# A change to a kernel

A Trainium2 kernel in raw Bass. Each change is traced through the code before it is run; then its result is given, and at the end why.

## The inputs

The reference program's inputs, by name, type and shape:

~~~text
L0_attn_x: float32 [1, 2048, 128]
L0_attn_Wqkv: float32 [128, 384]
L0_attn_Wproj: float32 [128, 128]
L0_ffn_Wqkv: float32 [6, 128, 3072]
L0_ffn_q_scale: float32 [6, 64]
L0_ffn_k_scale: float32 [6, 64]
L0_ffn_Wo: float32 [6, 1024, 128]
L0_ffn_ln_g: float32 [6, 128]
L0_ffn_ln_b: float32 [6, 128]
L0_ffn_W1: float32 [6, 128, 682]
L0_ffn_b1: float32 [6, 682]
L0_ffn_W2: float32 [6, 341, 128]
L0_ffn_b2: float32 [6, 128]
~~~

## The kernel

This version passes the check below. Parts that the changes do not touch are left out, as marked.

~~~python
from contextlib import ExitStack
import concourse.bass as bass
from concourse import mybir
F32 = mybir.dt.float32
BF16 = mybir.dt.bfloat16
I32 = mybir.dt.int32
ALU = mybir.AluOpType
ACT = mybir.ActivationFunctionType
AX_X = mybir.AxisListType.X
P = 128
TILE = 128
WINDOW = 32
DH = 64
PAIRS = 8
HALVES = 2
PPH = PAIRS // HALVES
HEADS_PER_HALF = 2 * PPH
BANK = 512
DEPTH = 6
HIDDEN = 341
HCH = [(0, 128), (128, 128), (256, HIDDEN - 256)]
QK_SCALE = 8.0
EPS = 1e-5
NEWTON = 3
ROOT_STEPS = 3 + 3 * NEWTON
def bass_macaron(nc, x_t, w_qkv, w_o, w_1, w_2, vecs, qk_scales, trig, rebase, mask, ident, causal,
                 a_wqkv, a_wproj, out_t):
    T = x_t.shape[1]
    TILES = T // TILE
    CHUNKS = T // BANK
    ctx = ExitStack()
    with ctx:
        def sb(name, shape, dt=F32):
            return ctx.enter_context(nc.sbuf_tensor(name, shape, dt))
        def sem(name):
            return ctx.enter_context(nc.semaphore(name))
        banks = [ctx.enter_context(nc.psum_tensor(f"bank{i}", [P, BANK], F32)) for i in range(8)]
        proj = banks[0:2]
        tran = banks[2:4]
        score = banks[4:6]
        outp = banks[6:8]
        wqkv = sb("wqkv", [P, 3 * PAIRS * P])
        wo = sb("wo", [P, PAIRS, P])
        w1 = sb("w1", [P, 2 * HIDDEN])
        w2 = sb("w2", [P, 3, P])
        vec = sb("vec", [P, 9])
        qks = sb("qks", [P, 4, DH])
        trig_sb = sb("trig_sb", [P, 4, TILES, DH])
        tab = sb("tab", [P, 4, TILES, DH])
        reb = sb("reb", [P, 1])
        maskb = sb("maskb", [P, 2, P], BF16)
        identb = sb("identb", [P, P], BF16)
        identf = sb("identf", [P, P])
        causalb = sb("causalb", [P, P], BF16)
        mean_w = sb("mean_w", [P, P])
        awqkv = sb("awqkv", [P, 3 * P])
        awproj = sb("awproj", [P, P])
        xm = sb("xm", [P, T])
        xT = sb("xT", [P, T])
        xA = sb("xA", [P, T + 1])
        xB = sb("xB", [P, T + 1])
        xq = sb("xq", [P, TILE])
        xv = sb("xv", [P, TILE])
        raw = sb("raw", [P, 2 * HALVES, BANK])
        sq = sb("sq", [P, HALVES, BANK])
        ssq = sb("ssq", [P, 2 * HALVES, HEADS_PER_HALF])
        root_s = sb("root_s", [P, 2 * HALVES * HEADS_PER_HALF])
        root_t = sb("root_t", [P, 2 * HALVES * HEADS_PER_HALF])
        rnorm = sb("rnorm", [P, 2 * HALVES, HEADS_PER_HALF])
        sinp = sb("sinp", [P, 2 * HALVES, BANK])
        qk = sb("qk", [P, 2 * HALVES, BANK])
        qz = sb("qz", [P, PAIRS, 4, 2, WINDOW])
        kT = sb("kT", [P, PAIRS, WINDOW + TILE])
        pb = sb("pb", [P, HALVES, BANK])
        mx = sb("mx", [P, HALVES, HEADS_PER_HALF])
        sm = sb("sm", [P, HALVES, HEADS_PER_HALF])
        rinv = sb("rinv", [P, HALVES, HEADS_PER_HALF])
        pT = sb("pT", [P, HALVES, PPH, P])
        v_area = sb("v_area", [P, 2 * HALVES, BANK])
        vt = v_area[:, 0:HALVES, :]
        vs = v_area[:, HALVES:, :]
        oT = sb("oT", [P, PAIRS, TILE])
        xc, xsq = raw[:, 0:2, :], raw[:, 2:4, :]
        xh, xn = sinp[:, 0:2, :], sinp[:, 2:4, :]
        rstd = sb("rstd", [P, BANK // P])
        ffn_area = sb("ffn_area", [P, 6, BANK])
        gate = ffn_area[:, 0:3, :]
        hid = ffn_area[:, 3:6, :]
        ld_const = sem("ld_const")
        ld_qkv, ld_o, ld_ffn, ld_scales = sem("ld_qkv"), sem("ld_o"), sem("ld_ffn"), sem("ld_scales")
        pe_tq, pe_tk, pe_tp = sem("pe_tq"), sem("pe_tk"), sem("pe_tp")
        pe_qk, pe_v, pe_s, pe_o, pe_y = (sem(s) for s in ("pe_qk", "pe_v", "pe_s", "pe_o", "pe_y"))
        act_qz, act_kt, act_pt = sem("act_qz"), sem("act_kt"), sem("act_pt")
        act_raw, act_sq, act_v, act_exp, act_o = (sem(s) for s in ("act_raw", "act_sq", "act_v", "act_exp", "act_o"))
        act_xq, act_xv = sem("act_xq"), sem("act_xv")
        dve_ssq, dve_cos, dve_rope, dve_halo = (sem(s) for s in ("dve_ssq", "dve_cos", "dve_rope", "dve_halo"))
        dve_max, dve_sub, dve_sum, dve_rinv, dve_y = (
            sem(s) for s in ("dve_max", "dve_sub", "dve_sum", "dve_rinv", "dve_y"))
        pool_sin, pool_qk, pool_pn, dve_xb = (sem(s) for s in ("pool_sin", "pool_qk", "pool_pn", "dve_xb"))
        pool_tab, pool_init, pool_vz = sem("pool_tab"), sem("pool_init"), sem("pool_vz")
        pool_held, dve_zero, dve_masks = sem("pool_held"), sem("dve_zero"), sem("dve_masks")
        root_done, f_root, n_root = sem("root_done"), sem("f_root"), sem("n_root")
        v_moved = [sem(f"v_moved{h}") for h in range(HALVES)]
        v_carried = sem("v_carried")
        f_mean, f_xc, f_sq, f_var, f_spread, f_xh, f_xn = (
            sem(s) for s in ("f_mean", "f_xc", "f_sq", "f_var", "f_spread", "f_xh", "f_xn"))
        f_gate, f_up, f_gelu, f_hid, f_down, f_x, f_shift = (
            sem(s) for s in ("f_gate", "f_up", "f_gelu", "f_hid", "f_down", "f_x", "f_shift"))
        n_mean, n_xc, n_sq, n_var, n_spread, n_x, n_shift = (
            sem(s) for s in ("n_mean", "n_xc", "n_sq", "n_var", "n_spread", "n_x", "n_shift"))
        h_x = sem("h_x")
        c_proj, c_evac, c_s, c_max, c_neg, c_exp, c_inv, c_t, c_pt, c_o, c_on, c_ot, c_otc, c_y, c_x = (
            sem(s) for s in ("c_proj", "c_evac", "c_s", "c_max", "c_neg", "c_exp", "c_inv", "c_t", "c_pt",
                             "c_o", "c_on", "c_ot", "c_otc", "c_y", "c_x"))
        out_done = sem("out_done")
        def heads(ap):
            return ap.rearrange("p (h d) -> p h d", d=DH)
        def per_head(ap):
            return ap.unsqueeze(2).broadcast_to([P, HEADS_PER_HALF, DH])
        def over_heads(ap, n=DH):
            return ap.unsqueeze(1).broadcast_to([P, HEADS_PER_HALF, n])
        def tile_steps(eng, step):
            step(0, None, None)
            step(1, 0, None)
            step(2, 1, 0)
            with eng.Fori(3, TILES) as a:
                step(a, a - 1, a - 2)
            step(None, TILES - 1, TILES - 2)
            step(None, None, TILES - 1)
        def glob(layer, t):
            return None if t is None else layer * TILES + t
        def tile_of(buf, t):
            return buf[:, t * TILE:(t + 1) * TILE] if isinstance(t, int) else buf[:, bass.ds(t * TILE, TILE)]
        CNT = CHUNKS
        def pe_attention(pe, L):
            def step(a, b, c):
                na, nb, nq = glob(L, a), glob(L, b), glob(L, c)
                if b is not None:
                    for h in range(HALVES):
                        pe.wait_ge(pool_qk, nb * 4 + (h + 1) + 1)
                        pe.wait_ge(act_kt, nb * 2 + 1)
                        if c is not None:
                            pe.wait_ge(act_pt, nq * 2 + 1)
                        for j in range(PPH):
                            last = nc.tensor.transpose(tran[h][:, j * P:(j + 1) * P],
                                                       qk[:, h, j * P:(j + 1) * P], identf[:, :])
                        last.then_inc(pe_tq, 1)
                if a is not None:
                    pe.wait_ge(act_xq, na + 2)
                    pe.wait_ge(act_sq, na * 4 + 1)
                    if c is not None:
                        pe.wait_ge(act_v, nq * 2 + 1)
                        pe.wait_ge(dve_y, nq + 1)
                    for h in range(HALVES):
                        nc.tensor.matmul(proj[h][:, :], xq[:, :], wqkv[:, h * BANK:(h + 1) * BANK],
                                         start=True, stop=True).then_inc(pe_qk, 1)
                if b is not None:
                    for h in range(HALVES):
                        pe.wait_ge(pool_qk, nb * 4 + (h + 3) + 1)
                        pe.wait_ge(act_qz, nb * 2 + (h + 1) + 1)
                        for j in range(PPH):
                            last = nc.tensor.transpose(tran[h][:, j * P:(j + 1) * P],
                                                       qk[:, 2 + h, j * P:(j + 1) * P], identf[:, :])
                        last.then_inc(pe_tk, 1)
                if a is not None:
                    for h in range(HALVES):
                        pe.wait_ge(act_sq, na * 4 + (h + 1) + 1)
                        nc.tensor.matmul(proj[h][:, :], xq[:, :],
                                         wqkv[:, PAIRS * P + h * BANK:PAIRS * P + (h + 1) * BANK],
                                         start=True, stop=True).then_inc(pe_qk, 1)
                if c is not None:
                    pe.wait_ge(act_xv, nq + 2)
                    for h in range(HALVES):
                        if a is not None:
                            pe.wait_ge(act_sq, na * 4 + (h + 3) + 1)
                        elif b is not None:
                            pe.wait_ge(act_sq, nb * 4 + 4 + 1)
                        if a is None:
                            pe.wait_ge(dve_y, nq + 1)
                            pe.wait_ge(act_v, nq * 2 + 1)
                        nc.tensor.matmul(proj[h][:, :], xv[:, :],
                                         wqkv[:, 2 * PAIRS * P + h * BANK:2 * PAIRS * P + (h + 1) * BANK],
                                         start=True, stop=True).then_inc(pe_v, 1)
                    for h in range(HALVES):
                        pe.wait_ge(pool_pn, nq * 2 + (h + 1) + 1)
                        if b is not None:
                            pe.wait_ge(act_kt, nb * 2 + (h + 1) + 1)
                        else:
                            pe.wait_ge(act_pt, nq * 2 + 1)
                        for j in range(PPH):
                            last = nc.tensor.transpose(tran[h][:, j * P:(j + 1) * P],
                                                       pb[:, h, j * P:(j + 1) * P], identf[:, :])
                        last.then_inc(pe_tp, 1)
                if b is not None:
                    first = 0 if (isinstance(b, int) and b == 0) else 1
                    pe.wait_ge(dve_halo, nb + 2)
                    pe.wait_ge(dve_sub, nb * 2 + 1)
                    if c is not None:
                        pe.wait_ge(act_o, nq * 2 + 1)
                    for h in range(HALVES):
                        pe.wait_ge(act_kt, nb * 2 + (h + 1) + 1)
                        nc.tensor.matmul(score[h][:, :].rearrange("p (j k) -> p j k", k=P), identb[:, :],
                                         maskb[:, first, :].unsqueeze(1).broadcast_to([P, PPH, P]),
                                         start=True, stop=False, skip_group_check=True)
                        for j in range(PPH):
                            for w in range(4):
                                u, wl = divmod(w, 2)
                                pr = h * PPH + j
                                last = nc.tensor.matmul(
                                    score[h][64 * wl:64 * wl + 64, j * P + u * 64:j * P + u * 64 + 64],
                                    qz[:, pr, w, :, :].rearrange("p a q -> p (a q)"),
                                    kT[:, pr, WINDOW * w:WINDOW * w + 64],
                                    start=False, stop=(j == PPH - 1 and w == 3), skip_group_check=True)
                        last.then_inc(pe_s, 1)
                if c is not None:
                    for h in range(HALVES):
                        dst = (outp, score)[h]
                        pe.wait_ge(act_pt, nq * 2 + (h + 1) + 1)
                        pe.wait_ge(act_v, nq * 2 + (h + 1) + 1)
                        pe.wait_ge(v_moved[h], (nq + 1) * 16)
                        if isinstance(c, int) and c == 0:
                            pe.wait_ge(pool_vz, L + 2)
                        else:
                            pe.wait_ge(v_carried, (L * (TILES - 1) + c) * 16)
                        pe.wait_ge(act_o, nq * 2 + 1)
                        if h == 1:
                            pe.wait_ge(dve_sub, (nq + (2 if b is not None else 1)) * 2 + 1)
                        for j in range(PPH):
                            for w in (0, 2, 1, 3):
                                u, wl = divmod(w, 2)
                                src = vt if wl else vs
                                last = nc.tensor.matmul(
                                    dst[u][:, (j * 2 + wl) * 64:(j * 2 + wl) * 64 + 64],
                                    src[64 * u:64 * u + 64, h, j * P:(j + 1) * P],
                                    pT[64 * u:64 * u + 64, h, j, 64 * wl:64 * wl + 64],
                                    start=True, stop=True, skip_group_check=True)
                        last.then_inc(pe_o, 1)
                    for h in range(HALVES):
                        pe.wait_ge(act_o, nq * 2 + (h + 1) + 1)
                        for j in range(PPH):
                            pr = h * PPH + j
                            last = nc.tensor.matmul(proj[0][:, 0:TILE], wo[:, pr, :], oT[:, pr, :],
                                                    start=(pr == 0), stop=(pr == PAIRS - 1))
                    last.then_inc(pe_y, 1)
            pe.wait_ge(ld_qkv, (L + 1) * 16)
            pe.wait_ge(ld_o, (L + 1) * 16)
            tile_steps(pe, step)
        def variance(squares):
            for m in range(BANK // P):
                last = nc.tensor.matmul(proj[0][:, m:m + 1], squares[:, m * P:(m + 1) * P], mean_w[:, 0:1],
                                        start=True, stop=True, skip_group_check=True)
            return last
        def spread_roots():
            for m in range(BANK // P):
                last = nc.tensor.matmul(proj[0][:, m * P:(m + 1) * P], rstd[:, m:m + 1].broadcast_to([P, P]),
                                        identf[:, :], start=True, stop=True, skip_group_check=True)
            return last
        def pe_ffn(pe, L):
            def mean(j):
                if j == 0:
                    pe.wait_ge(dve_y, (L + 1) * TILES + 1)
                    pe.wait_ge(dve_xb, (L + 1) * TILES + 1)
                else:
                    pe.wait_ge(f_xh, L * CNT + j + 1)
                nc.tensor.matmul(proj[0][:, :], mean_w[:, :], xB[:, j * BANK:(j + 1) * BANK],
                                 start=True, stop=True).then_inc(f_mean, 1)
            def var(j):
                pe.wait_ge(f_sq, L * CNT + j + 2)
                variance(xsq[:, j % 2, :]).then_inc(f_var, 1)
            def spread(j):
                pe.wait_ge(f_root, (L * CNT + j + 1) * ROOT_STEPS + 1)
                spread_roots().then_inc(f_spread, 1)
            def up(j, k):
                off, n = HCH[k]
                pe.wait_ge(f_xn, L * CNT + j + 2)
                pe_bank = banks[2 + 2 * k], banks[3 + 2 * k]
                if j > 0:
                    pe.wait_ge(f_hid, (L * CNT + j - 1) * 3 + k + 2)
                nc.tensor.matmul(pe_bank[1][0:n, :], w1[:, HIDDEN + off:HIDDEN + off + n], xn[:, j % 2, :],
                                 start=True, stop=True).then_inc(f_gate, 1)
                nc.tensor.matmul(pe_bank[0][0:n, :], w1[:, off:off + n], xn[:, j % 2, :],
                                 start=True, stop=True).then_inc(f_up, 1)
            def down(j):
                pe.wait_ge(f_x, L * CNT + j + 1)
                for k, (off, n) in enumerate(HCH):
                    pe.wait_ge(f_hid, (L * CNT + j) * 3 + k + 2)
                    last = nc.tensor.matmul(proj[1][:, :], w2[0:n, k, :], hid[0:n, k, :],
                                            start=(k == 0), stop=(k == 2))
                last.then_inc(f_down, 1)
            pe.wait_ge(ld_ffn, (L + 1) * 64)
            mean(0)
            var(0)
            spread(0)
# ... lines 294 to 304 left out
        def act_attention(act, L):
            def step(a, b, c):
                na, nb, nq = glob(L, a), glob(L, b), glob(L, c)
                def parts(kind):
                    for e in (2 * kind, 2 * kind + 1):
                        act.wait_ge(pe_qk, na * 4 + (e + 1) + 1)
                        act.wait_ge(pool_sin, na * 4 + 1)
                        act.wait_ge(dve_cos, na * 4 + 1)
                        nc.scalar.activation(raw[:, e, :], proj[e % 2][:, :], ACT.Copy).then_inc(act_raw, 1)
                        act.wait_ge(dve_ssq, na * 4 + max(0, e - 1) + 1)
                        nc.scalar.activation(sq[:, e % 2, :], proj[e % 2][:, :], ACT.Square).then_inc(act_sq, 1)
                if a is not None:
                    act.wait_ge(pe_qk, na * 4 + 1)
                    nc.scalar.activation(xq[:, :], tile_of(xA, a), ACT.Copy).then_inc(act_xq, 1)
                if c is not None:
                    act.wait_ge(pe_v, nq * 2 + 1)
                    nc.scalar.activation(xv[:, :], tile_of(xA, c), ACT.Copy).then_inc(act_xv, 1)
                if b is not None:
                    for h in range(HALVES):
                        act.wait_ge(pe_tq, nb * 2 + (h + 1) + 1)
                        act.wait_ge(pe_s, nb * 2 + 1)
                        for e in range(2):
                            last = nc.scalar.activation(
                                qz[64 * e:64 * e + 64, h * PPH:(h + 1) * PPH, :, e, :],
                                tran[h][64 * e:64 * e + 64, :].rearrange("p (j w q) -> p j w q", w=4, q=WINDOW),
                                ACT.Copy)
                        last.then_inc(act_qz, 1)
                if a is not None:
                    parts(0)
                if b is not None:
                    act.wait_ge(dve_halo, nb + 2)
                    for h in range(HALVES):
                        act.wait_ge(pe_tk, nb * 2 + (h + 1) + 1)
                        nc.scalar.activation(kT[:, h * PPH:(h + 1) * PPH, WINDOW:],
                                             tran[h][:, :].rearrange("p (j t) -> p j t", t=TILE),
                                             ACT.Copy).then_inc(act_kt, 1)
                if a is not None:
                    parts(1)
                if c is not None:
                    act.wait_ge(pe_o, nq * 2 + 1)
                    if not (isinstance(c, int) and c == 0):
                        act.wait_ge(v_carried, (L * (TILES - 1) + c) * 16)
                    for h in range(HALVES):
                        act.wait_ge(pe_v, nq * 2 + (h + 1) + 1)
                        nc.scalar.activation(vt[:, h, :], proj[h][:, :], ACT.Copy).then_inc(act_v, 1)
                    for h in range(HALVES):
                        act.wait_ge(pe_tp, nq * 2 + (h + 1) + 1)
                        nc.scalar.activation(pT[:, h, :, :].rearrange("p j q -> p (j q)"), tran[h][:, :],
                                             ACT.Copy).then_inc(act_pt, 1)
                if b is not None:
                    for h in range(HALVES):
                        act.wait_ge(dve_sub, nb * 2 + (h + 1) + 1)
                        nc.scalar.activation(pb[:, h, :], pb[:, h, :], ACT.Exp, scale=QK_SCALE)\
                            .then_inc(act_exp, 1)
                if c is not None:
                    act.wait_ge(pe_y, nq + 1)
                    for h in range(HALVES):
                        src = (outp, score)[h]
                        act.wait_ge(pe_o, nq * 2 + (h + 1) + 1)
                        for e in range(2):
                            for u in range(2):
                                last = nc.scalar.activation(
                                    oT[64 * e:64 * e + 64, h * PPH:(h + 1) * PPH, 64 * u:64 * u + 64]
                                    .rearrange("p j (w q) -> p j w q", q=WINDOW),
                                    src[u][64 * e:64 * e + 64, :]
                                    .rearrange("p (j w e q) -> p j w e q", w=2, e=2, q=WINDOW)[:, :, :, e, :],
                                    ACT.Copy)
                        last.then_inc(act_o, 1)
            act.wait_ge(f_shift, L * CNT + 1)
            tile_steps(act, step)
        def act_ffn(act, L):
            act.wait_ge(ld_ffn, (L + 1) * 64)
            def square(j):
                act.wait_ge(f_xc, L * CNT + j + 2)
                if j >= 2:
                    act.wait_ge(f_var, L * CNT + j - 1 + 1)
                nc.scalar.activation(xsq[:, j % 2, :], xc[:, j % 2, :], ACT.Square).then_inc(f_sq, 1)
            square(0)
            for j in range(CHUNKS):
                if j + 1 < CHUNKS:
                    square(j + 1)
                for k, (off, n) in enumerate(HCH):
                    act.wait_ge(f_gate, (L * CNT + j) * 3 + k + 2)
                    if j > 0:
                        act.wait_ge(f_hid, (L * CNT + j - 1) * 3 + k + 2)
                    nc.scalar.activation(gate[0:n, k, :], banks[3 + 2 * k][0:n, :], ACT.Gelu,
                                         bias=vec[0:n, 6 + k:7 + k]).then_inc(f_gelu, 1)
        def shift(dst, src, start, n):
            if isinstance(start, int):
                now, later = slice(start, start + n), slice(start + 1, start + 1 + n)
            else:
                now, later = bass.ds(start, n), bass.ds(start + 1, n)
            nc.vector.tensor_copy(dst[0:64, now], src[0:64, now])
            return nc.vector.tensor_copy(dst[64:P, later], src[64:P, now])
        def inverse_root(dve, src, floor, floor_op, y, done, base):
            w = src.shape[1]
            s_, t_ = root_s[:, 0:w], root_t[:, 0:w]
            nc.vector.tensor_scalar(s_, src, floor, None, floor_op).then_inc(done, 1)
            dve.wait_ge(done, base + 1)
            nc.vector.tensor_scalar(t_.bitcast(I32), s_.bitcast(I32), 1, None, ALU.arith_shift_right)\
                .then_inc(done, 1)
            dve.wait_ge(done, base + 2)
            nc.vector.tensor_scalar(y.bitcast(I32), t_.bitcast(I32), -1.0, float(0x5f3759df), ALU.mult, ALU.add)\
                .then_inc(done, 1)
            for i in range(NEWTON):
                dve.wait_ge(done, base + 3 + 3 * i)
                nc.vector.tensor_tensor(t_, y, y, ALU.mult).then_inc(done, 1)
                dve.wait_ge(done, base + 4 + 3 * i)
                nc.vector.scalar_tensor_tensor(t_, t_, -0.5, s_, ALU.mult, ALU.mult).then_inc(done, 1)
                dve.wait_ge(done, base + 5 + 3 * i)
                nc.vector.scalar_tensor_tensor(y, t_, 1.5, y, ALU.add, ALU.mult).then_inc(done, 1)
        def dve_attention(dve, L):
            def table(i, t):
                return tab[:, i, t, :] if isinstance(t, int) else \
                    tab[:, i, bass.ds(t, 1), :].rearrange("p a d -> p (a d)")
            def cosine_and_sums(t, n, e):
                dve.wait_ge(act_raw, n * 4 + (e + 1) + 1)
                dve.wait_ge((pe_tq, pe_tk)[e // 2], n * 2 + 1)
                nc.vector.tensor_tensor(heads(qk[:, e, :]), heads(raw[:, e, :]), over_heads(table(e // 2 * 2, t)),
                                        ALU.mult).then_inc(dve_cos, 1)
                dve.wait_ge(act_sq, n * 4 + (e + 1) + 1)
                nc.vector.tensor_reduce(ssq[:, e, :], heads(sq[:, e % 2, :]), AX_X, ALU.add).then_inc(dve_ssq, 1)
            def rotate(n, e):
                dve.wait_ge(pool_sin, n * 4 + (e + 1) + 1)
                dve.wait_ge(dve_cos, n * 4 + (e + 1) + 1)
                nc.vector.tensor_tensor(qk[:, e, :], qk[:, e, :], sinp[:, e, :], ALU.add).then_inc(dve_rope, 1)
            def step(a, b, c):
                na, nb, nq = glob(L, a), glob(L, b), glob(L, c)
                if b is not None:
                    dve.wait_ge(pe_s, nb * 2 + 1)
                    if isinstance(b, int) and b == 0:
                        nc.vector.memset(kT[:, :, 0:WINDOW], 0.0).then_inc(dve_halo, 1)
                    else:
                        dve.wait_ge(act_kt, nb * 2 + 1)
                        nc.vector.tensor_scalar(kT[:, :, 0:WINDOW], kT[:, :, TILE:TILE + WINDOW], reb[:, 0:1], None,
                                                ALU.mult).then_inc(dve_halo, 1)
                if a is not None:
# ... lines 442 to 451 left out
                if b is not None:
                    for h in range(HALVES):
                        dve.wait_ge(pe_s, nb * 2 + (h + 1) + 1)
                        dve.wait_ge(dve_sub, nb * 2 + 1)
                        nc.vector.tensor_reduce(mx[:, h, :], heads(score[h][:, :]), AX_X, ALU.max)\
                            .then_inc(dve_max, 1)
                        dve.wait_ge(dve_max, nb * 2 + (h + 1) + 1)
                        dve.wait_ge(pe_tp, nb * 2 + 1)
                        nc.vector.tensor_tensor(heads(pb[:, h, :]), heads(score[h][:, :]), per_head(mx[:, h, :]),
                                                ALU.subtract).then_inc(dve_sub, 1)
                    for h in range(HALVES):
                        dve.wait_ge(act_exp, nb * 2 + (h + 1) + 1)
# ... lines 464 to 469 left out
                if c is not None:
                    dve.wait_ge(pe_y, nq + 2)
                    xt = tile_of(xT, c)
                    nc.vector.tensor_tensor(xt, proj[0][:, 0:TILE], xt, ALU.add).then_inc(dve_y, 1)
                    dve.wait_ge(dve_y, nq + 2)
                    shift(xB, xT, c * TILE, TILE).then_inc(dve_xb, 1)
            dve.wait_ge(pool_tab, L + 2)
# ... lines 477 to 479 left out
            def centre(j):
                dve.wait_ge(f_mean, L * CNT + j + 2)
                if j >= 2:
                    dve.wait_ge(f_xh, L * CNT + j - 1 + 1)
                    dve.wait_ge(f_sq, L * CNT + j - 1 + 1)
                nc.vector.tensor_tensor(xc[:, j % 2, :], xB[:, j * BANK:(j + 1) * BANK], proj[0][:, :],
                                        ALU.subtract).then_inc(f_xc, 1)
            def root(j):
                dve.wait_ge(f_var, L * CNT + j + 2)
                inverse_root(dve, proj[0][:, 0:BANK // P], EPS, ALU.add, rstd[:, :], f_root,
                             (L * CNT + j) * ROOT_STEPS + 1)
            def norm(j):
                dve.wait_ge(f_spread, L * CNT + j + 2)
                if j >= 2:
                    dve.wait_ge(f_xn, L * CNT + j - 1 + 1)
                nc.vector.tensor_tensor(xh[:, j % 2, :], xc[:, j % 2, :], proj[0][:, :], ALU.mult)\
                    .then_inc(f_xh, 1)
                dve.wait_ge(f_xh, L * CNT + j + 2)
                if j >= 2:
                    dve.wait_ge(f_up, (L * CNT + j - 1) * 3 + 1)
                nc.vector.tensor_scalar(xn[:, j % 2, :], xh[:, j % 2, :], vec[:, 0:1], vec[:, 1:2],
                                        ALU.mult, ALU.add).then_inc(f_xn, 1)
# ... lines 502 to 524 left out
        def hold(pool):
            pool.sem_inc(pool_held, 1)
        def fold_scales(pool, k):
            pool.wait_ge(ld_scales, (k + 1) * 16)
            hold(pool)
            for i in range(4):
                last = nc.gpsimd.tensor_tensor(tab[:, i, :, :], trig_sb[:, i, :, :],
                                               qks[:, i, :].unsqueeze(1).broadcast_to([P, TILES, DH]), ALU.mult)
            last.then_inc(pool_tab, 1)
        def pool_attention(pool, L):
            def sine(t, n, e):
                pool.wait_ge(act_raw, n * 4 + (e + 1) + 1)
                pool.wait_ge(dve_rope, n * 4 + 1)
                i = e // 2 * 2 + 1
                tb = tab[:, i, t, :] if isinstance(t, int) else \
                    tab[:, i, bass.ds(t, 1), :].rearrange("p a d -> p (a d)")
                half = DH // 2
                hold(pool)
                for o in range(2):
# ... lines 544 to 548 left out
            def step(a, b, c):
                na, nb, nq = glob(L, a), glob(L, b), glob(L, c)
                if a is not None:
                    for e in range(4):
# ... lines 553 to 559 left out
                if isinstance(b, int) and b == 0:
                    pool.wait_ge(pe_o, nb * 2 + 1)
                    hold(pool)
                    nc.gpsimd.memset(vs[:, :, :], 0.0).then_inc(pool_vz, 1)
# ... lines 564 to 571 left out
        def pool_ffn(pool, L):
            pool.wait_ge(dve_cos, (L + 1) * TILES * 4 + 1)
            fold_scales(pool, L + 1)
        def sp_layer(sp, L, l):
# ... lines 576 to 584 left out
            sp.dma_start(qks[:, :, :], qk_scales[bass.ds(l + 1, 1), :, :].rearrange("a i d -> a (i d)")
                         .broadcast_to([P, 4 * DH]).rearrange("p (i d) -> p i d", d=DH)).then_inc(ld_scales, 16)
            def step(a, b, c):
                if c is None:
                    return
                nq = glob(L, c)
                if isinstance(c, int) and c == 0:
                    sp.wait_ge(pool_vz, L + 2)
                for h in range(HALVES):
                    sp.wait_ge(act_v, nq * 2 + (h + 1) + 1)
                    sp.dma_start(vs[WINDOW:P, h, :], vt[0:P - WINDOW, h, :]).then_inc(v_moved[h], 16)
                if not (isinstance(c, int) and c == TILES - 1):
                    sp.wait_ge(pe_o, nq * 2 + 2 + 1)
                    sp.dma_start(vs[0:WINDOW, :, :], vt[P - WINDOW:P, :, :]).then_inc(v_carried, 16)
            tile_steps(sp, step)
            sp.wait_ge(pe_v, (L + 1) * TILES * 2 + 1)
# ... lines 601 to 605 left out
        def pe_norm(pe, blk):
            for j in range(CHUNKS):
# ... lines 608 to 612 left out
                elif blk == 1:
                    pe.wait_ge(h_x, j + 2)
                    pe.wait_ge(f_xh, DEPTH * CNT + 1)
                else:
                    pe.wait_ge(c_x, TILES + 1)
                nc.tensor.matmul(proj[0][:, :], mean_w[:, :], xm[:, j * BANK:(j + 1) * BANK],
                                 start=True, stop=True).then_inc(n_mean, 1)
                pe.wait_ge(n_sq, n + 2)
                variance(xsq[:, 0, :]).then_inc(n_var, 1)
                pe.wait_ge(n_root, (n + 1) * ROOT_STEPS + 1)
                spread_roots().then_inc(n_spread, 1)
        def act_norm(act, blk):
            for j in range(CHUNKS):
                n = blk * CHUNKS + j
                act.wait_ge(n_xc, n + 2)
                nc.scalar.activation(xsq[:, 0, :], xc[:, 0, :], ACT.Square).then_inc(n_sq, 1)
# ... lines 629 to 643 left out
        def dve_half_step(dve, blk):
            dve.wait_ge(f_x, (blk + 1) * DEPTH * CNT + 1)
            for j in range(CHUNKS):
                s = slice(j * BANK, (j + 1) * BANK)
                nc.vector.scalar_tensor_tensor(xm[:, s], xT[:, s], 0.5, xm[:, s], ALU.mult, ALU.add)\
                    .then_inc(h_x, 1)
# ... lines 650 to 659 left out
        A_SCALE = float(P) ** -0.5
        NQ = 2 * CHUNKS
        NV = TILES // 4
        def groups(i):
            return [(g, min(4, i + 1 - 4 * g)) for g in range(i // 4 + 1)]
        GBASE = [sum(len(groups(m)) for m in range(i)) for i in range(TILES + 1)]
        def pe_causal(pe):
            pe.wait_ge(n_x, 2 * CHUNKS + 1)
            for n in range(NQ + NV):
                if n >= 2:
                    pe.wait_ge(c_evac, n - 1 + 1)
                if n < NQ:
                    kind, j = divmod(n, CHUNKS)
                    last = nc.tensor.matmul(proj[n % 2][:, :], awqkv[:, kind * P:(kind + 1) * P],
                                            xT[:, j * BANK:(j + 1) * BANK], start=True, stop=True)
                else:
                    for m in range(4):
                        t = (n - NQ) * 4 + m
                        last = nc.tensor.matmul(proj[n % 2][:, m * P:(m + 1) * P], xT[:, t * P:(t + 1) * P],
                                                awqkv[:, 2 * P:3 * P], start=True, stop=True,
                                                skip_group_check=True)
                last.then_inc(c_proj, 1)
            pe.wait_ge(c_evac, NQ + NV + 1)
            def scores(i):
                if i >= 1:
                    pe.wait_ge(c_exp, i + 1)
                for g, m in groups(i):
                    diag = g == i // 4
                    last = nc.tensor.matmul(sbank[g][:, 0:m * P], qT2[:, i * P:(i + 1) * P],
                                            kT2[:, g * BANK:g * BANK + m * P], start=True, stop=not diag,
                                            skip_group_check=True)
                    if diag:
                        last = nc.tensor.matmul(sbank[g][:, (m - 1) * P:m * P], identb[:, :], causalb[:, :],
                                                start=False, stop=True, skip_group_check=True)
                last.then_inc(c_s, 1)
            scores(0)
            for i in range(TILES):
# ... lines 697 to 699 left out
                for g, m in groups(i):
# ... lines 701 to 703 left out
                    for e in range(m):
                        last = nc.tensor.transpose(tbank[n % 2][:, e * P:(e + 1) * P],
                                                   p2[:, i % 2, (4 * g + e) * P:(4 * g + e + 1) * P], identf[:, :])
                    last.then_inc(c_t, 1)
                if i >= 1:
                    pe.wait_ge(c_otc, i + 1)
                for g, m in groups(i):
                    pe.wait_ge(c_pt, GBASE[i] + g + 2)
                    for e in range(m):
                        t = 4 * g + e
                        last = nc.tensor.matmul(proj[0][:, 0:P], pt2[:, t, :], v2[:, t, :],
                                                start=(t == 0), stop=(t == i))
                last.then_inc(c_o, 1)
                pe.wait_ge(c_on, i + 2)
                nc.tensor.transpose(proj[0][:, P:2 * P], on2[:, :], identf[:, :]).then_inc(c_ot, 1)
                pe.wait_ge(c_otc, i + 2)
                if i >= 1:
                    pe.wait_ge(c_x, i + 1)
                nc.tensor.matmul(proj[1][:, 0:P], awproj[:, :], ot2[:, :], start=True, stop=True)\
                    .then_inc(c_y, 1)
        def act_causal(act):
            for n in range(NQ + NV):
                act.wait_ge(c_proj, n + 2)
                if n < NQ:
                    kind, j = divmod(n, CHUNKS)
                    dst = (qT2, kT2)[kind][:, j * BANK:(j + 1) * BANK]
                else:
                    dst = v2[:, (n - NQ) * 4:(n - NQ) * 4 + 4, :].rearrange("p t d -> p (t d)")
                nc.scalar.activation(dst, proj[n % 2][:, :], ACT.Copy).then_inc(c_evac, 1)
            for i in range(TILES):
                act.wait_ge(c_neg, i + 2)
# ... lines 735 to 745 left out
        gmax = sb("gmax", [P, 2, 4])
        c_gmax, c_sum = sem("c_gmax"), sem("c_sum")
        def dve_causal(dve):
            def maxima(i):
                dve.wait_ge(c_s, i + 2)
                k = len(groups(i))
                for g, m in groups(i):
                    nc.vector.tensor_reduce(gmax[:, i % 2, g:g + 1], sbank[g][:, 0:m * P], AX_X, ALU.max)\
                        .then_inc(c_gmax, 1)
                dve.wait_ge(c_gmax, GBASE[i + 1] + 1)
                nc.vector.tensor_reduce(st[:, i % 2, 0:1], gmax[:, i % 2, 0:k], AX_X, ALU.max).then_inc(c_max, 1)
                dve.wait_ge(c_max, i + 2)
                nc.vector.tensor_scalar(st[:, i % 2, 1:2], st[:, i % 2, 0:1], -A_SCALE, None, ALU.mult)\
                    .then_inc(c_neg, 1)
# ... lines 760 to 783 left out
        LOADS = 8
        PE_SEMS = [pe_tq, pe_tk, pe_tp, pe_qk, pe_v, pe_s, pe_o, pe_y, f_mean, f_var, f_spread, f_gate, f_up,
                   f_down, n_mean, n_var, n_spread, c_proj, c_s, c_t, c_o, c_ot, c_y]
        ACT_SEMS = [act_xq, act_xv, act_qz, act_kt, act_pt, act_raw, act_sq, act_v, act_exp, act_o, f_sq, f_gelu, n_sq, c_evac,
                    c_exp]
        DVE_SEMS = [dve_ssq, dve_cos, dve_rope, dve_halo, dve_max, dve_sub, dve_sum, dve_rinv, dve_y,
                    dve_xb, dve_zero, root_done, f_root, n_root, f_xc, f_xh, f_xn, f_hid, f_x, f_shift, n_xc, n_x,
                    n_shift, h_x, c_max, c_neg, c_inv, c_pt, c_on, c_otc, c_x, c_gmax, c_sum]
        POOL_SEMS = [pool_sin, pool_qk, pool_pn, pool_tab, pool_init, pool_vz]
        def start_at_one(eng, sems):
            for s in sems:
                eng.sem_inc(s, 1)
        block = ctx.enter_context(nc.Block())
        @block.sync
        def _(sp):
# ... lines 799 to 806 left out
            sp.dma_start(qks[:, :, :], qk_scales[0:1, :, :].rearrange("a i d -> a (i d)")
                         .broadcast_to([P, 4 * DH]).rearrange("p (i d) -> p i d", d=DH)).then_inc(ld_scales, 16)
            sp.dma_start(wqkv[:, :], w_qkv[0, :, :]).then_inc(ld_qkv, 16)
            sp.dma_start(wo[:, :, :], w_o[0, :, :].rearrange("(j r) c -> r j c", r=P)).then_inc(ld_o, 16)
# ... lines 811 to 821 left out
        def _(pool):
            start_at_one(pool, POOL_SEMS)
            nc.gpsimd.memset(mean_w[:, :], 1.0 / P)
            nc.gpsimd.memset(qz[:, :, :, :, :], 0.0).then_inc(pool_init, 1)
            pool.wait_ge(ld_const, LOADS * 16)
            fold_scales(pool, 0)
            for blk in range(2):
                pool.wait_ge(n_shift, (blk + 1) * CHUNKS + 1)
                with pool.Fori(0, DEPTH) as l:
                    pool_attention(pool, l + blk * DEPTH)
                    pool_ffn(pool, l + blk * DEPTH)
# ... lines 833 to 847 left out
        def _(dve):
            start_at_one(dve, DVE_SEMS)
            def no_token_before():
                nc.vector.memset(xA[64:P, 0:1], 0.0)
                nc.vector.memset(xB[64:P, 0:1], 0.0).then_inc(dve_zero, 1)
            no_token_before()
            dve.wait_ge(ld_const, LOADS * 16)
            nc.vector.tensor_copy(identb[:, :], identf[:, :])
            nc.vector.tensor_copy(causalb[:, :], mask32[:, 2, :])
            nc.vector.tensor_copy(maskb[:, :, :], mask32[:, 0:2, :]).then_inc(dve_masks, 1)
            dve_norm(dve, 0)
            for blk in range(2):
# ... lines 860 to 863 left out
                if blk == 0:
# ... lines 865 to 867 left out
                    dve_norm(dve, 2)
        @block.tensor
        def _(pe):
            start_at_one(pe, PE_SEMS)
            pe_norm(pe, 0)
            pe.wait_ge(dve_masks, 1)
            for blk in range(2):
                with pe.Fori(0, DEPTH) as l:
                    pe_attention(pe, l + blk * DEPTH)
                    pe_ffn(pe, l + blk * DEPTH)
                if blk == 0:
                    pe_norm(pe, 1)
                    pe_causal(pe)
                    pe_norm(pe, 2)
def _constants(T):
    import numpy as np
    half = np.arange(0, DH, 2, dtype=np.float32)
    inv_freq = (np.float32(1.0) / np.power(np.float32(10000.0), half / np.float32(DH))).astype(np.float32)
    t = np.arange(T, dtype=np.float32)
    ang = (t[:, None] * inv_freq[None, :]).astype(np.float32).astype(np.float64)
    ang = np.concatenate([ang, ang], -1)
    base = ((half + 0.4 * DH) / (1.4 * DH)).astype(np.float32).astype(np.float64)
    base = np.concatenate([base, base])
    power = (np.arange(T) % TILE - TILE // 2) / (WINDOW // 2)
    scale = base[None, :] ** power[:, None]
    sign = np.where(np.arange(DH) < DH // 2, -1.0, 1.0)[None, :]
    tabs = np.stack([np.cos(ang) * scale, sign * np.sin(ang) * scale, np.cos(ang) / scale, sign * np.sin(ang) / scale])
    trig = tabs.reshape(4, T // TILE, TILE, DH).transpose(2, 0, 1, 3).astype(np.float32)
    rebase = np.tile(base ** (TILE / (WINDOW // 2)), 2)[:, None].astype(np.float32)
    q = np.arange(P) % WINDOW
    wl = np.arange(P) // 64
    j = np.arange(P) % 64
    u = np.arange(P) // 64
    band = (j[None, :] >= q[:, None]) & (j[None, :] <= q[:, None] + WINDOW)
    start = band & ~((wl[:, None] == 0) & (u[None, :] == 0) & (j[None, :] < WINDOW))
    mask = np.where(np.stack([start, band], 1), 0.0, -1e30).astype(np.float32)
    ident = np.eye(P, dtype=np.float32)
    causal = np.where(np.arange(P)[:, None] >= np.arange(P)[None, :], 0.0, -1e30).astype(np.float32)
    return trig, rebase, mask, ident, causal
def kernel(**inputs):
# ... lines 908 to 913 left out
    T = x.shape[1]
    trig, rebase, mask, ident, causal = _constants(T)
    def again(a):
        return np.concatenate([a, a[:1]], 0)
    def swap(a):
        return np.concatenate([a[:, DH // 2:], a[:, :DH // 2]], 1)
    qs, ks = g["L0_ffn_q_scale"], g["L0_ffn_k_scale"]
    scales = again(np.stack([qs, swap(qs), ks, swap(ks)], 1))
# ... lines 922 to 936 left out
    ap = {k: nc.dram_tensor(k + "_dram", v.shape, mb.dt.from_np(v.dtype), kind="ExternalInput").ap() for k, v in arrays.items()}
    out = nc.dram_tensor("out_t_dram", (P, T), mb.dt.float32, kind="ExternalOutput").ap()
# ... lines 939 to 944 left out
~~~

## The check

Each version is built for the chip and then run in the instruction-level simulator with its race detector on. The run must end, and the outputs must be finite and agree with the reference within bounds. A version can fail by a data race, a semaphore race, a deadlock, NaN or inf, wrong values, a read of memory that it has not written, or a refusal by the build. The simulator fills memory that was never written with NaN and refuses most reads of bytes that still belong to an earlier tile. The race detector takes semaphore waits and drains, with what follows from them, as order. Queue order serves between TensorE's matmuls and transposes, except in the row-tile case below; on another engine it does not order a compute instruction's write after an earlier compute instruction's read, whatever the distance. It also counts as data races, when nothing orders them, two engines on one PSUM bank and 32-partition quadrant, reads included; two matmuls from different row tiles of one tiling mode into one bank and quadrant; and two Pool instructions in which different Q7 cores both read or both write the same 16 partitions, the cores being counted from each operand's start partition. A wait on an engine's compute instruction covers its earlier compute instructions. Most reads of SBUF or PSUM bytes last written under another tensor's name are refused, padding included.

## Change 1, to the kernel above

~~~diff
--- before.py
+++ after.py
@@ -98,7 +98,7 @@
             sem(s) for s in ("dve_max", "dve_sub", "dve_sum", "dve_rinv", "dve_y"))
         pool_sin, pool_qk, pool_pn, dve_xb = (sem(s) for s in ("pool_sin", "pool_qk", "pool_pn", "dve_xb"))
         pool_tab, pool_init, pool_vz = sem("pool_tab"), sem("pool_init"), sem("pool_vz")
-        pool_held, dve_zero, dve_masks = sem("pool_held"), sem("dve_zero"), sem("dve_masks")
+        pool_held, pe_held, dve_zero, dve_masks = sem("pool_held"), sem("pe_held"), sem("dve_zero"), sem("dve_masks")
         root_done, f_root, n_root = sem("root_done"), sem("f_root"), sem("n_root")
         v_moved = [sem(f"v_moved{h}") for h in range(HALVES)]
         v_carried = sem("v_carried")
@@ -195,8 +195,6 @@
                     first = 0 if (isinstance(b, int) and b == 0) else 1
                     pe.wait_ge(dve_halo, nb + 2)
                     pe.wait_ge(dve_sub, nb * 2 + 1)
-                    if c is not None:
-                        pe.wait_ge(act_o, nq * 2 + 1)
                     for h in range(HALVES):
                         pe.wait_ge(act_kt, nb * 2 + (h + 1) + 1)
                         nc.tensor.matmul(score[h][:, :].rearrange("p (j k) -> p j k", k=P), identb[:, :],
@@ -214,7 +212,6 @@
                         last.then_inc(pe_s, 1)
                 if c is not None:
                     for h in range(HALVES):
-                        dst = (outp, score)[h]
                         pe.wait_ge(act_pt, nq * 2 + (h + 1) + 1)
                         pe.wait_ge(act_v, nq * 2 + (h + 1) + 1)
                         pe.wait_ge(v_moved[h], (nq + 1) * 16)
@@ -223,20 +220,21 @@
                         else:
                             pe.wait_ge(v_carried, (L * (TILES - 1) + c) * 16)
                         pe.wait_ge(act_o, nq * 2 + 1)
-                        if h == 1:
-                            pe.wait_ge(dve_sub, (nq + (2 if b is not None else 1)) * 2 + 1)
+                        pe.sem_inc(pe_held, 1)
                         for j in range(PPH):
-                            for w in (0, 2, 1, 3):
-                                u, wl = divmod(w, 2)
+                            for wl in range(2):
                                 src = vt if wl else vs
-                                last = nc.tensor.matmul(
-                                    dst[u][:, (j * 2 + wl) * 64:(j * 2 + wl) * 64 + 64],
-                                    src[64 * u:64 * u + 64, h, j * P:(j + 1) * P],
-                                    pT[64 * u:64 * u + 64, h, j, 64 * wl:64 * wl + 64],
-                                    start=True, stop=True, skip_group_check=True)
+                                for e, u in ((0, 0), (1, 1), (0, 1), (1, 0)):
+                                    at = (h * PPH + j) * 2 + wl
+                                    last = nc.tensor.matmul(
+                                        outp[u][64 * e:64 * e + 64, at * WINDOW:(at + 1) * WINDOW],
+                                        src[64 * u:64 * u + 64, h, j * P + e * DH:j * P + (e + 1) * DH],
+                                        pT[64 * u:64 * u + 64, h, j,
+                                           (wl * 2 + e) * WINDOW:(wl * 2 + e + 1) * WINDOW],
+                                        start=True, stop=True, skip_group_check=True)
                         last.then_inc(pe_o, 1)
                     for h in range(HALVES):
-                        pe.wait_ge(act_o, nq * 2 + (h + 1) + 1)
+                        pe.wait_ge(act_o, nq * 2 + 2 + 1)
                         for j in range(PPH):
                             pr = h * PPH + j
                             last = nc.tensor.matmul(proj[0][:, 0:TILE], wo[:, pr, :], oT[:, pr, :],
@@ -358,18 +356,11 @@
                             .then_inc(act_exp, 1)
                 if c is not None:
                     act.wait_ge(pe_y, nq + 1)
-                    for h in range(HALVES):
-                        src = (outp, score)[h]
-                        act.wait_ge(pe_o, nq * 2 + (h + 1) + 1)
-                        for e in range(2):
-                            for u in range(2):
-                                last = nc.scalar.activation(
-                                    oT[64 * e:64 * e + 64, h * PPH:(h + 1) * PPH, 64 * u:64 * u + 64]
-                                    .rearrange("p j (w q) -> p j w q", q=WINDOW),
-                                    src[u][64 * e:64 * e + 64, :]
-                                    .rearrange("p (j w e q) -> p j w e q", w=2, e=2, q=WINDOW)[:, :, :, e, :],
-                                    ACT.Copy)
-                        last.then_inc(act_o, 1)
+                    act.wait_ge(pe_o, nq * 2 + 2 + 1)
+                    for u in range(2):
+                        nc.scalar.activation(oT[:, :, 64 * u:64 * u + 64],
+                                             outp[u][:, :].rearrange("p (j q) -> p j q", q=64), ACT.Copy)\
+                            .then_inc(act_o, 1)
             act.wait_ge(f_shift, L * CNT + 1)
             tile_steps(act, step)
         def act_ffn(act, L):
~~~

### Trace

1. The hunks in order.
- Semaphores: `pe_held` is added.
- PE, scores: the wait on `act_o` at `nq * 2 + 1` before the `score` matmuls goes.
- PE, probabilities times values: `dst = (outp, score)[h]` and the `dve_sub` wait for h == 1 go. `pe.sem_inc(pe_held, 1)` is added. Each [128, 64] output becomes two [64, 32] outputs in `outp[u]` (banks 6 and 7).
- PE, output projection: the wait becomes `nq * 2 + 2 + 1` for both h.
- ACT: eight copies from `outp` and `score` become two copies from `outp[u]` into `oT`, each raising `act_o`.

2. Meaning of the pT columns. Scores write `score[h][64 * wl:64 * wl + 64, j * P + u * 64:...]` with stationary `qz[:, pr, w, :, :]` flattened "(a q)". The partition is therefore 64wl + 32e + q, and the column is 128j + 64u + key. After the transpose and copy, `pT[64u + key, h, j, 64wl + 32e + q]` holds it. The new moving operand takes `(wl * 2 + e) * WINDOW`. For wl=1, e=0 this is columns 64..95, and for wl=1, e=1 it is 96..127. Both match.

3. Values. Head e of pair j sits in v columns 128h' + 64e, and the stationary operand is `j * P + e * DH` for 64 columns. For j=3, e=1 this is 448..511, inside 512. The window w = 2u + wl covers keys from 64u + 32wl - 32. With wl=1 these are tokens 64u..64u+63, rows 64u of `vt`. With wl=0 they are shifted back by 32, rows 64u of `vs`, which the DMA fills as `vs[WINDOW:P] <- vt[0:P - WINDOW]`. `src = vt if wl else vs` agrees.

4. Output columns. `at = (h * PPH + j) * 2 + wl`. First: h=0, j=0, wl=0 gives 0, columns 0..31. Middle: h=1, j=0, wl=1 gives 9, columns 288..319. Last: h=1, j=3, wl=1 gives 15, columns 480..511. All 16 blocks are distinct and fill one 2 KiB bank on both partition halves, so ACT reads no unwritten column. ACT views `outp[u]` as "p (j q)" with q=64, so pair pr gets columns 64pr + 32wl + q. These land in `oT[64e + d, pr, 64u + 32wl + q]`, and the token of window 2u + wl is 64u + 32wl + q. The old code put head e on partitions 64e as well, which is what `wo[:, pr, :]` expects. Shapes on both sides are [128, 8, 64].

5. Do different row tiles meet in one bank? The operands start at partition 64u, so the row tile is u, and the destination is always `outp[u]`. The order (e,u) = (0,0), (1,1), (0,1), (1,0) gives bank 6 low half, bank 7 low after high, then bank 6 high half. Row tile 0 touches only bank 6 and row tile 1 only bank 7, for both h. Column tiles may share a bank on disjoint partitions. The collision rule for row tiles is not met.

6. Do the repeated `start=True` matmuls spoil each other? By the Trainium skill's "PSUM — Partial Sum Buffer", such a matmul clears bits, not data, over the bank and the quadrants written. Every block here is one complete matmul, so nothing later accumulates onto it. h=1 clearing the bits of h=0's columns is harmless.

7. Legality. K=64 at partition 0 or 64, output at partition 0 or 64 with M=64, N=32, fp32 output in one bank. The skill's "Advanced Engine Details and Errata" page lists 64x64 tiling. The stationary and moving operands start on the same partition 64u. The ACT output is fp32 SBUF and its input a full PSUM bank.

8. Counts of `act_o`. It starts at 1. Previously there was one raise per h; now there is one per u, so two per tile still. After tile nq = 0 it is 3, and after nq = 5 it is 13. The PE wait `nq * 2 + 1` for nq = 6 is 13, all of tile 5 evacuated. This wait stands before each h in the PV loop, so the rewrite of banks 6 and 7 follows ACT's reads. The projection wait of 15 at nq = 6 needs both copies. Waiting on 14 would have missed tokens 64..127, and no printed wait uses it any more.

9. Does the larger projection wait close a cycle? PE raises `pe_o` for both h before it waits. ACT needs `pe_y` at `nq + 1` (the previous tile) and `pe_o` at `nq * 2 + 3`. Earlier in the same ACT step come `pT`, needing `pe_tp`, and the exp, needing `dve_sub` of b. Those depend on `pe_tp` and on `pe_s` of b, which PE issues before PV. At c = TILES-1 with a and b None, exp is skipped. No edge returns to the projection.

10. The removed `act_o` wait before the scores: what did it protect? ACT read `score` for h=1; those reads are gone. Remaining users of banks 4 and 5 in attention are PE writes and DVE maximum and subtract. `pe.wait_ge(dve_sub, nb * 2 + 1)` stays: for nb=4 it is 9, all eight subtracts of tiles 0..3. The scores' inputs are held by `act_kt`, `act_qz` and `dve_halo`. Could something rely on `pe_s` implying the earlier `act_o`? `qz` and the halo of `kT` are guarded by `pe_s` against the PE's own reads, and `pb` is guarded by `pe_tp`. None concerns `oT` or `outp`.

11. The removed `dve_sub` wait at h == 1 kept PV out of `score` while DVE read it. PV no longer writes there. DVE on banks 4 and 5 beside PE on 6 and 7 are different banks.

12. `oT` and `proj[0]`. ACT waits `pe_y` at `nq + 1` before overwriting `oT`, so the last projection has read it. PE writes `proj[0]` after `act_v` at `nq * 2 + 3` from the h=1 pass, so V is evacuated. DVE's read of the previous result is covered by `dve_y` at `nq + 1`.

13. Move to the FFN and back. `up(0, 2)` writes banks 6 and 7. It stands behind `dve_y` of the last tile, hence `pe_y`, hence both `act_o`. `up(0, 1)` writes banks 4 and 5, last read by DVE subtracts; the `dve_y` wait covers those earlier DVE instructions. For the next layer, PE has waited in `down` for every `f_hid`. The matching DVE lines are left out but not changed.

14. `last.then_inc(pe_o, 1)` now sits on (e,u) = (1,0), and earlier row-tile-1 matmuls must also be done. The skill's "TensorE: Matmul & The Clock Gate" states that matmuls complete in program order across tiles, so one increment on the last is sound. SP's `vs` carry at `nq * 2 + 3` and ACT's `vt` overwrite at the next tile rest on that too.

15. `pe_held` has no waiter in the printed code, so no wait can be met by it. It follows the waits on the PE sequencer and removes no order. PE already executes `sem_inc` in `start_at_one`. One more semaphore stays below the 256 on the core, of which some are reserved.

16. Weighing: the layout, the counts and both removed waits close. The riskiest new access is the pair of row tiles writing interleaved blocks of `outp`; `outp[u]` paired with partitions 64u closes it, and `act_o` at `nq * 2 + 1` guards the rewrite. Left over is only a builder or detector rule on 64x64 fp32 tiles that the printed facts do not cover. The forecast is a pass.

Verdict before the run: it passes the check (chance of passing: 89 in 100).

### Result

The version passed the check.

## Why change 1 passed

A near version failed with a data race:

~~~text
PsumBankConflict: PSUM bank conflict (core 0): Activation READ(bank6) and the earlier PE WRITE(bank6) both use PSUM bank 6, partitions 0-31, and nothing orders them: the earlier instruction is PE instruction #219 and engine Activation is only synchronized with PE instructions through #190.
Prior Instruction I-5338 :  PE Matmult out=[dt.float32@bank6_set+480:[[512, 64], [1, 32]]] in=[dt.float32@pT_set+960:[[1024, 64], [1, 32]], dt.float32@v_area_set+896:[[2048, 64], [1, 64]]] start_tensor_calc=True stop_tensor_calc=True tile_size=(64, 64) tile_position=(0, 0) 
[cut]
~~~

From that version to this one:

~~~diff
--- before.py
+++ after.py
@@ -235,5 +235,5 @@
                         last.then_inc(pe_o, 1)
                     for h in range(HALVES):
-                        pe.wait_ge(act_o, nq * 2 + (h + 1) + 1)
+                        pe.wait_ge(act_o, nq * 2 + 2 + 1)
                         for j in range(PPH):
                             pr = h * PPH + j
@@ -357,11 +357,9 @@
                 if c is not None:
                     act.wait_ge(pe_y, nq + 1)
-                    for h in range(HALVES):
-                        act.wait_ge(pe_o, nq * 2 + (h + 1) + 1)
-                        for u in range(2):
-                            last = nc.scalar.activation(
-                                oT[:, h * PPH:(h + 1) * PPH, 64 * u:64 * u + 64],
-                                outp[u][:, h * 256:(h + 1) * 256].rearrange("p (j q) -> p j q", q=64), ACT.Copy)
-                        last.then_inc(act_o, 1)
+                    act.wait_ge(pe_o, nq * 2 + 2 + 1)
+                    for u in range(2):
+                        nc.scalar.activation(oT[:, :, 64 * u:64 * u + 64],
+                                             outp[u][:, :].rearrange("p (j q) -> p j q", q=64), ACT.Copy)\
+                            .then_inc(act_o, 1)
             act.wait_ge(f_shift, L * CNT + 1)
             tile_steps(act, step)
~~~

Both values of h now write disjoint columns of the same two banks, `outp[u]`, so separate banks no longer keep ACT's read of one h apart from PE's writes of the other, and disjoint columns do not. The weakest place is ACT's read after h=0 is done while h=1 is still writing. `act.wait_ge(pe_o, nq * 2 + 2 + 1)` keeps it right: `pe_o` starts at 1 and rises once per h, so tile 0 waits for 3, which is both halves.

The near version waited `nq * 2 + (h + 1) + 1`, which is 2 for tile 0 at h=0, then read `outp[u][:, h * 256:(h + 1) * 256]`. Its message names a PE write at `bank6_set+480`. With `pT_set+960` (512+384+64) and `v_area_set+896` (512+384), that is h=1, j=3, wl=1, e=0, u=0. PE instruction #219 is thus an h=1 write, and Activation was synchronized only through #190, likely the end of h=0. The read of columns 0 to 255 and the write of 480 to 511 share no byte. The rule comes from the check's text and the message, and the PSUM page agrees: two engines on one bank and quadrant must be ordered, even at disjoint columns.

In the old kernel h=1 went to `score`, so the wait per h was enough. The opposite direction, PE rewriting after ACT's read, is held by `pe.wait_ge(act_o, nq * 2 + 1)`.

On a chip. No chip run of this version is shown, and a pass in the simulator leaves that open.

The trace in hindsight. Step 3 has a slip: it prints "128h' + 64e" for the v columns, where the code has `j * P + e * DH`, that is 128j + 64e; its example, 448..511 for j=3 and e=1, is right. The pass was forecast correctly, but the trace closed its real risk only in part. Step 9 quotes the deciding value, "`pe_o` at `nq * 2 + 3`", and uses it only to test for a deadlock. No step asks whether ACT may read `outp[u]` between the two h passes. Step 16 names row tiles as the riskiest access and `act_o` as the guard of the rewrite, not `pe_o` as the guard of the read. Steps 4, 5 and 8 recount correctly: blocks 0 to 15, one row tile per bank, `act_o` at 13 for nq = 6. The result settles, for the checker, step 16's doubt over 64x64 fp32 tiles, and agrees with step 15 that `pe_held` does no harm. Step 13 rests partly on left-out DVE lines.

To carry over. When a change moves two passes that had separate PSUM banks into shared banks, check that the reading engine waits for the last pass writing each bank and quadrant, even where its columns come from the first pass alone, or that the later pass waits for that read.
